# A change to a kernel

A Trainium2 kernel in raw Bass. Each change is traced through the code before it is run; then its result is given, and at the end why.

## The inputs

From the reference program:

~~~python
kernel_name = 'mk_lm_tower_d1_tok_ids1024_r4_3bb9a3'
~~~

The reference program's inputs, by name, type and shape:

~~~text
x: int32 [8, 256]
L0_tok_emb: float32 [7500, 256]
L0_tok_attn_w: float32 [4, 4, 256, 256]
L0_tok_attn_b: float32 [4, 4, 256]
L0_tok_ln_a: float32 [4, 2, 256]
L0_tok_ln_b: float32 [4, 2, 256]
L0_tok_w1: float32 [4, 256, 1024]
L0_tok_b1: float32 [4, 1024]
L0_tok_w2: float32 [4, 1024, 256]
L0_tok_b2: float32 [4, 256]
L0_tok_norm_a: float32 [256]
L0_tok_norm_b: float32 [256]
L0_attn_gamma: float32 [256]
L0_attn_w_qkv: float32 [256, 3072]
L0_attn_w_out: float32 [1024, 256]
L0_attn_pm_k: float32 [16, 16, 64]
L0_attn_pm_v: float32 [16, 16, 64]
L0_ffn_gate_w: float32 [256, 16]
L0_ffn_gate_b: float32 [16]
L0_ffn_ew1: float32 [16, 256, 512]
L0_ffn_ew3: float32 [16, 256, 512]
L0_ffn_ew2: float32 [16, 512, 256]
L0_ffn_sw1: float32 [2, 256, 512]
L0_ffn_sw3: float32 [2, 256, 512]
L0_ffn_sw2: float32 [2, 512, 256]
~~~

## The kernel

This version passes the check below. Parts that the changes do not touch are left out, as marked.

~~~python
import concourse.bass as bass
from concourse import mybir
from contextlib import ExitStack
import numpy as np
F32 = mybir.dt.float32
I32 = mybir.dt.int32
U32 = mybir.dt.uint32
ALU = mybir.AluOpType
ACT = mybir.ActivationFunctionType
AX = mybir.AxisListType
P = 128
B, S, D = 8, 256, 256
NT = S // P
KD = D // P
PAIRS = B // 2
L, H, DK, F, V = 4, 16, 16, 1024, 7500
FT = F // P
TOK_EPS = 1e-6
HEADS2, DH2, PM = 16, 64, 16
INNER = HEADS2 * DH2
# ... lines 21 to 23 left out
E, TOPK, HID, SHARED = 16, 2, 512, 2
N = B * S
CAP = -(-(N * TOPK * 5) // (E * 4))
HT = HID // P
NEG = float(np.finfo(np.float32).min)
C_LNA, C_LNB, C_BQ, C_BK, C_B1, COLS = 0, 4, 8, 10, 12, 20
R_BV, R_BO, R_B2 = 0, 1, 2
BANKS = 4
class Tally:
# ... lines 33 to 40 left out
    def wait(self, eng, n=None, t=None):
        base = self.base if t is None else t * self.per
        eng.wait_ge(self.sem, base + self.credit + (self.n if n is None else n))
    def whole(self):
        assert self.n == self.per, (self.sem, self.n, self.per)
def embed_and_encoder(nc, io, h, wqkv, wout, s_w2):
    ctx = ExitStack()
    with ctx:
        sb = lambda name, shape, dt=F32: ctx.enter_context(nc.sbuf_tensor(name, shape, dt))
        pb = lambda name, shape: ctx.enter_context(nc.psum_tensor(name, shape, F32))
# ... lines 51 to 53 left out
        rows = [sb(f"rows{i}", [P, 3, D]) for i in range(2)]
        wqkvo = [w[:, 0:2048].rearrange("p (t k n) -> p t k n", t=4, k=KD) for w in weights]
        w1 = [w[:, 2048:4096].rearrange("p (k n) -> p k n", k=KD) for w in weights]
        w2 = [w[:, 4096:6144].rearrange("p (k n) -> p k n", k=FT) for w in weights]
        ident = sb("ident", [P, P])
        qmask = sb("qmask", [P, 2])
        half = sb("half", [P, NT])
        idx = sb("idx", [P, B * NT], I32)
        idxf = sb("idxf", [P, B * NT])
        idxn = sb("idxn", [P, B * NT])
        idxu = sb("idxu", [P, B * NT], U32)
        pe_sb = sb("pe_sb", [P, NT, D])
# ... lines 66 to 68 left out
        den = [sb(f"den{a}", [P, NT]) for a in range(2)]
        rstd = [sb(f"rstd{a}", [P, NT]) for a in range(2)]
        yn = [sb(f"yn{a}", [P, NT, D]) for a in range(2)]
# ... lines 72 to 84 stand in the diff
        bank = [pb(f"bank{i}", [P, 512]) for i in range(BANKS)]
        ptp = [pb(f"ptp{i}", [P, 2, NT, P]) for i in range(2)]
# ... lines 87 to 94 stand in the diff
        place = {u: (i % BANKS, i // BANKS) for i, u in enumerate(order)}
        s_const = sem("s_const")
        s_idx = sem("s_idx")
        s_gather = sem("s_gather")
        s_h = sem("s_h")
        s_w = [sem(f"s_w{i}") for i in range(2)]
# ... lines 101 to 109 stand in the diff
        def acquire(pe, t, u):
            b, use = place[u]
            pe.wait_ge(s_free[b], t * USES + use + 1)
# ... lines 113 to 119 left out
        def release(ins, u):
            ins.then_inc(s_free[place[u][0]], 1)
        def evacuated(eng, t, u):
            b, use = place[u]
            eng.wait_ge(s_free[b], t * USES + use + 2)
# ... lines 125 to 131 left out
        def _(sp):
            sp.dma_start(idx[:], io["idx"]).then_inc(s_idx, 16)
            sp.dma_start(pe_sb[:], io["pe"]).then_inc(s_const, 16)
            sp.dma_start(ident[:], io["ident"]).then_inc(s_const, 16)
            sp.dma_start(qmask[:], io["qmask"]).then_inc(s_const, 16)
            for l in range(L):
                if l >= 2:
                    sp.wait_ge(sems["dve_step"], FIRST + names["dve_step"] * (l - 1) * PAIRS)
                sp.dma_start(weights[l % 2][:], io["wtok"][l]).then_inc(s_w[l % 2], 16)
                sp.dma_start(cols[l % 2][:], io["cols"][l]).then_inc(s_w[l % 2], 16)
                sp.dma_start(rows[l % 2][:], io["rows"][l].partition_broadcast(P)).then_inc(s_w[l % 2], 16)
# ... lines 143 to 145 left out
        def _(pool):
            nc.gpsimd.memset(half[:], 0.5).then_inc(sems["sd_ready"], 1)
# ... lines 148 to 151 left out
            pool.wait_ge(sems["sd_ready"], 1)
            T = tallies()
            for l2, lp, p, t in turns(pool):
                for k in range(4):
                    a = k % 2
                    T["var_ready"].wait(pool, k + 1, t)
                    nc.gpsimd.tensor_tensor(sd[a][:], mv[a][:, :, 1], half[:], ALU.pow).then_inc(sems["sd_ready"], 1)
        @block.tensor
        def _(pe):
            pe.wait_ge(s_const, 48)
            for l2, lp, p, t in turns(pe):
# ... lines 163 to 165 left out
                wq, wk, wv, wo = (wqkvo[lp][:, i] for i in range(4))
                def transposed(a, name, src, ready, n):
                    g = acquire(pe, t, (a, name, 0))
                    T[ready].wait(pe, n)
                    for k in range(KD):
                        for i in range(NT):
                            last = pe.transpose(g[:, k * S + i * P:k * S + i * P + P],
                                                src[:, i, k * P:(k + 1) * P], ident[:])
                    filled(last, (a, name, 0))
# ... lines 175 to 188 left out
                def scores(grp):
# ... lines 190 to 193 left out
                    qt, c = (grp % 4) // 2, grp % 2
# ... lines 195 to 204 left out
                def turn_probs(u):
                    a, i = divmod(u, 16)
                    if u >= 2:
                        T["pt_dve" if u % 2 == 0 else "pt_act"].wait(pe, u // 2)
                    evacuated(pe, t, (a, "S", i))
                    for x in range(2):
                        for kb in range(NT):
                            last = pe.transpose(ptp[u % 2][:, x, kb, :], probs[u % 8][:, x, kb * P:(kb + 1) * P], ident[:])
                    last.then_inc(sems["pt_full"], 1)
                def pv(u):
                    a, i = divmod(u, 16)
                    if i == 0:
                        evacuated(pe, t, (a, "v", 0))
# ... lines 218 to 229 stand in the diff
                    evacuated(pe, t, (a, "y2T", 0))
                    for i in range(4):
                        u = (a, "w1", i)
                        g = acquire(pe, t, u)
                        for m in range(2):
                            f = 2 * i + m
                            for k in range(KD):
                                last = pe.matmul(g[:, m * S:(m + 1) * S], w1[lp][:, k, f * P:(f + 1) * P],
                                                 yT[a][:, k, :], start=(k == 0), stop=(k == KD - 1))
                        filled(last, u)
                def ffn_down(a):
                    for i in range(4):
                        evacuated(pe, t, (a, "w1", i))
                    token_major(a, "w2", aT[a], w2[lp], FT)
                if True:
                    transposed(0, "yT", yn[0], "yn_ready", 1)
                    transposed(1, "yT", yn[1], "yn_ready", 2)
                    pe.wait_ge(s_w[lp], l2 * (16 * NLOAD) + 16 * NLOAD)
                    for a in range(2):
                        evacuated(pe, t, (a, "yT", 0))
                        feature_major(a, "q", wq)
                        feature_major(a, "k", wk)
                        token_major(a, "v", yT[a], wv, KD)
                    for grp in range(9):
# ... lines 254 to 262 stand in the diff
                                u = 4 * (grp - 1) + j
                                turn_probs(u)
                                if u >= 2:
# ... lines 266 to 275 stand in the diff
                    ffn_up(1)
                    ffn_down(1)
        @block.scalar
        def _(act):
            for l2, lp, p, t in turns(act):
# ... lines 281 to 283 left out
                def y_out(a, name, ln):
                    u = (a, name, 0)
                    g = take(act, t, u)
                    for k in range(KD):
                        last = nc.scalar.activation(yT[a][:, k, :], g[:, k * S:(k + 1) * S], ACT.Identity,
                                                    scale=cols[lp][:, C_LNA + 2 * ln + k:C_LNA + 2 * ln + k + 1],
                                                    bias=cols[lp][:, C_LNB + 2 * ln + k:C_LNB + 2 * ln + k + 1])
                    release(last, u)
                def exps(u):
                    a, i = divmod(u, 16)
                    un = (a, "S", i)
                    T["max_ready"].wait(act, u + 1)
                    g = bank[place[un][0]]
                    qt, c, j = i // 8, (i // 4) % 2, i % 4
                    for x in range(2):
                        col = qt * H + 8 * c + 2 * j + x
                        last = nc.scalar.activation(probs[u % 8][:, x, :], g[:, x * S:(x + 1) * S], ACT.Exp,
                                                    bias=nmax[a][:, col:col + 1], accum_out=rsum[a][:, col:col + 1])
                    release(last, un)
# ... lines 303 to 312 stand in the diff
                    for m in range(2):
                        f = 2 * i + m
                        last = nc.scalar.activation(aT[a][:, f, :], g[:, m * S:(m + 1) * S], ACT.Relu,
                                                    bias=cols[lp][:, C_B1 + f:C_B1 + f + 1])
                    release(last, u)
                if True:
                    act.wait_ge(s_w[lp], l2 * (16 * NLOAD) + 16 * NLOAD)
                    y_out(0, "yT", 0)
                    y_out(1, "yT", 0)
                    for a in range(2):
                        u = (a, "k", 0)
                        g = take(act, t, u)
                        for m in range(KD):
                            last = nc.scalar.activation(kT[a][:, m, :], g[:, m * S:(m + 1) * S], ACT.Identity,
                                                        bias=cols[lp][:, C_BK + m:C_BK + m + 1])
                        release(last, u)
                    for grp in range(9):
                        for j in range(4):
# ... lines 331 to 343 stand in the diff
        @block.vector
        def _(dve):
# ... lines 346 to 348 left out
            step = sems["dve_step"]
            nc.vector.tensor_copy(idxf[:], idx[:]).then_inc(step, 1)
            dve.wait_ge(step, 1)
            nc.vector.tensor_scalar(idxn[:], idxf[:], 0.0, float(V), ALU.is_lt, ALU.mult).then_inc(step, 1)
            dve.wait_ge(step, 2)
            nc.vector.tensor_tensor(idxf[:], idxf[:], idxn[:], ALU.add).then_inc(step, 1)
            dve.wait_ge(step, 3)
            nc.vector.tensor_scalar(idxn[:], idxf[:], 0.0, float(V - 1), ALU.max, ALU.min).then_inc(step, 1)
# ... lines 357 to 362 stand in the diff
            for l2, lp, p, t in turns(dve):
                T = tallies()
                for x in T.values():
                    x.turn(t)
                T["dve_step"].credit = FIRST
                chain = T["dve_step"]
                def link(ins):
                    chain.up(ins)
                def after():
                    chain.wait(dve)
# ... lines 373 to 375 left out
                def stats_of(a):
# ... lines 377 to 383 left out
                    last.then_inc(sems["var_ready"], 1)
                def normalise(a, k):
                    T["sd_ready"].credit = 1
                    T["sd_ready"].wait(dve, k)
# ... lines 388 to 391 left out
                    for i in range(NT):
                        last = nc.vector.tensor_scalar(yn[a][:, i, :], h[:, 2 * p + a, i, :], mv[a][:, i, 0:1],
                                                       rstd[a][:, i:i + 1], ALU.subtract, ALU.mult)
                    last.then_inc(sems["yn_ready"], 1)
                def q_out(a):
                    u = (a, "q", 0)
                    g = take(dve, t, u)
                    for odd in range(2):
                        for m in range(KD):
                            last = nc.vector.tensor_scalar(qm[a][:, odd, m, :], g[:, m * S:(m + 1) * S],
                                                           cols[lp][:, C_BQ + m:C_BQ + m + 1], qmask[:, odd:odd + 1],
                                                           ALU.add, ALU.mult)
                    release(last, u)
# ... lines 405 to 412 stand in the diff
                    g = take(dve, t, (a, "S", i))
                    qt, c, j = i // 8, (i // 4) % 2, i % 4
                    col = qt * H + 8 * c + 2 * j
                    nc.vector.tensor_reduce(nmax[a][:, col:col + 2], g[:].rearrange("p (x s) -> p x s", x=2),
                                            AX.X, ALU.max, negate=True).then_inc(sems["max_ready"], 1)
# ... lines 418 to 432 stand in the diff
                    ins = nc.vector.tensor_tensor(h[:, 2 * p + a], h[:, 2 * p + a], g[:].rearrange("p (i d) -> p i d", i=NT), ALU.add)
                    release(ins, u)
                    evacuated(dve, t, u)
                    return nc.vector.tensor_tensor(h[:, 2 * p + a], h[:, 2 * p + a],
                                                   rows[lp][:, row:row + 1, :].to_broadcast((P, NT, D)), ALU.add)
                def relu(a, i):
                    u = (a, "w1", i)
                    g = take(dve, t, u)
                    for m in range(2):
                        f = 2 * i + m
                        last = nc.vector.tensor_scalar(aT[a][:, f, :], g[:, m * S:(m + 1) * S],
                                                       cols[lp][:, C_B1 + f:C_B1 + f + 1], 0.0, ALU.add, ALU.max)
                    release(last, u)
                if True:
                    dve.wait_ge(s_w[lp], l2 * (16 * NLOAD) + 16 * NLOAD)
# ... lines 448 to 454 left out
                    for grp in range(9):
                        for j in range(4):
                            if grp < 8:
# ... lines 458 to 465 stand in the diff
                    o_norm(1)
                    relu(0, 2)
                    relu(0, 3)
                    link(residual(1, "wo", R_BO))
                    stats_of(1)
                    normalise(1, 4)
                    link(residual(0, "w2", R_B2))
                    relu(1, 2)
                    relu(1, 3)
                    link(residual(1, "w2", R_B2))
                    chain.whole()
def windowed_attention(nc, io, h, wqkv, wout, s_w2):
    ctx = ExitStack()
    with ctx:
        sb = lambda name, shape, dt=F32: ctx.enter_context(nc.sbuf_tensor(name, shape, dt))
        pb = lambda name, shape: ctx.enter_context(nc.psum_tensor(name, shape, F32))
        sem = lambda name: ctx.enter_context(nc.semaphore(name))
        ident = sb("w_ident", [P, P])
# ... lines 484 to 487 left out
        pmv = sb("pmv", [PM, INNER])
# ... lines 489 to 496 left out
        yn = [sb(f"w_yn{a}", [P, NT, D]) for a in range(2)]
# ... lines 498 to 500 left out
        v = [sb(f"w_v{a}", [P, NT, INNER]) for a in range(2)]
        nmax = [sb(f"w_nmax{a}", [P, NT * HEADS2]) for a in range(2)]
        rsum = [sb(f"w_rsum{a}", [P, NT * HEADS2]) for a in range(2)]
# ... lines 504 to 510 stand in the diff
        ptp = [pb(f"w_ptp{i}", [P, 2, 2, P]) for i in range(2)]
        ops = [pb(f"w_ops{i}", [P, 512]) for i in range(2)]
        order = [(a, "yT", 0) for a in (0, 1)]
        order += [(a, n, i) for a in (0, 1) for n in "qkv" for i in range(4)]
        for g in range(8):
# ... lines 516 to 524 stand in the diff
        s_const = sem("w_const")
# ... lines 526 to 532 stand in the diff
        def tallies(t):
            T = {n: Tally(sems[n], per) for n, per in names.items()}
            for x in T.values():
# ... lines 536 to 547 left out
        def release(ins, u):
            ins.then_inc(s_free[place[u][0]], 1)
        def evacuated(eng, t, u):
            b, use = place[u]
            eng.wait_ge(s_free[b], t * USES + use + 2)
# ... lines 553 to 559 left out
        def _(pool):
            nc.gpsimd.memset(expo[:, 0, :], 0.5).then_inc(sems["sd_ready"], 1)
            nc.gpsimd.memset(expo[:, 1, :], -0.5).then_inc(sems["sd_ready"], 1)
            pool.wait_ge(sems["sd_ready"], 2)
            with pool.Fori(0, PAIRS) as t:
                T = tallies(t)
                for k in range(4):
                    a = k % 2
                    T["var_ready"].wait(pool, k + 1)
                    if k < 2:
                        ins = nc.gpsimd.tensor_tensor(sd[a][:], mv[a][:, :, 1], expo[:, 0, :], ALU.pow)
                    else:
                        ins = nc.gpsimd.tensor_tensor(sd2[a][:], den[a][:], expo[:, 1, :], ALU.pow)
                    ins.then_inc(sems["sd_ready"], 1)
        @block.tensor
        def _(pe):
            pe.wait_ge(s_const, 16 * NCONST)
            pe.wait_ge(s_w2, 32)
            with pe.Fori(0, PAIRS) as t:
                T = tallies(t)
                def y_T(a):
                    u = (a, "yT", 0)
                    g = acquire(pe, t, u)
                    T["yn_ready"].wait(pe, 1 + a)
# ... lines 584 to 621 left out
                def turn_probs(u):
                    a, i = divmod(u, 16)
                    if u >= 2:
                        T["pt_dve" if u % 2 == 0 else "pt_act"].wait(pe, u // 2)
                    evacuated(pe, t, (a, "S", i))
                    for x in range(2):
                        pe.transpose(ptp[u % 2][0:PM, x, 1, :], probs[u % 8][:, x, 0:PM], ident[:])
                        last = pe.transpose(ptp[u % 2][:, x, 0, :], probs[u % 8][:, x, PM:KEYS2], ident[:])
                    last.then_inc(sems["pt_full"], 1)
                def pv(u):
# ... lines 632 to 661 stand in the diff
                                             start=(k == 0), stop=(k == CT - 1))
                    filled(last, u)
                y_T(0)
                y_T(1)
                project(0)
                project(1)
                for grp in range(9):
                    if grp < 8:
# ... lines 670 to 677 stand in the diff
                            turn_probs(u)
                            if u >= 2:
# ... lines 680 to 687 stand in the diff
            act.wait_ge(s_const, 16 * NCONST)
            with act.Fori(0, PAIRS) as t:
                T = tallies(t)
                def y_out(a):
                    u = (a, "yT", 0)
                    g = take(act, t, u)
                    for k in range(KD):
                        last = nc.scalar.activation(yT[a][:, k, :], g[:, k * S:(k + 1) * S], ACT.Copy, scale=gamma[:, k:k + 1])
                    release(last, u)
                def exps(u):
                    a, i = divmod(u, 16)
                    un = (a, "S", i)
                    T["max_ready"].wait(act, u + 1)
# ... lines 701 to 705 left out
                                                    bias=nmax[a][:, col:col + 1], accum_out=rsum[a][:, col:col + 1])
                    release(last, un)
                def copy_pt(u):
# ... lines 709 to 720 stand in the diff
                    for i in range(4):
                        u = (a, "q", i)
                        g = take(act, t, u)
                        release(nc.scalar.activation(qT[a][:, 2 * i:2 * i + 2, :], g[:].rearrange("p (x s) -> p x s", x=2),
                                                     ACT.Copy, scale=float(DH2 ** -0.5)), u)
                    for i in range(2):
                        u = (a, "v", 2 * i)
                        g = take(act, t, u)
                        release(nc.scalar.activation(v[a][:, i, 0:512], g[:], ACT.Copy), u)
                for grp in range(9):
# ... lines 731 to 742 stand in the diff
                nc.vector.memset(scratch[:, i:i + 1], 0.0).then_inc(s_free[i], 1)
            dve.wait_ge(s_const, 16 * NCONST)
            for a in range(2):
                last = nc.vector.tensor_copy(kT[a][:, :, 0, 0:PM], pmk[:, :, 0, :])
                last = nc.vector.tensor_copy(kT[a][:, :, 1, 0:PM], pmk[:, :, 0, :])
            last.then_inc(sems["dve_step"], 1)
            with dve.Fori(0, PAIRS) as t:
                T = tallies(t)
                chain = T["dve_step"]
                chain.credit = FIRST
                T["sd_ready"].credit = 2
                def link(ins):
                    chain.up(ins)
                def after():
                    chain.wait(dve)
# ... lines 758 to 769 left out
                def encoder_norm(a):
                    T["sd_ready"].wait(dve, 1 + a)
# ... lines 772 to 783 left out
                def norms(a):
# ... lines 785 to 788 left out
                    nc.vector.tensor_tensor(den[a][:], den[a][:], mv2[a][:, :, 1], ALU.add).then_inc(sems["var_ready"], 1)
                def normalise(a):
                    T["sd_ready"].wait(dve, 3 + a)
                    for i in range(NT):
                        last = nc.vector.tensor_scalar(yn[a][:, i, :], h[:, 2 * t + a, i, :], mv2[a][:, i, 0:1],
                                                       sd2[a][:, i:i + 1], ALU.subtract, ALU.mult)
                    last.then_inc(sems["yn_ready"], 1)
                def mask_scores(u):
                    a, i = divmod(u, 16)
                    g = take(dve, t, (a, "S", i))
                    gv = g[:, 0:2 * KEYS2].rearrange("p (x s) -> p x s", x=2)
                    link(nc.vector.tensor_tensor(gv, gv, mask[:].to_broadcast((P, 2, KEYS2)), ALU.add))
                def row_max(u):
# ... lines 802 to 805 left out
                    nc.vector.tensor_reduce(nmax[a][:, base:base + 3:2], g[:, 0:2 * KEYS2].rearrange("p (x s) -> p x s", x=2),
                                            AX.X, ALU.max, negate=True).then_inc(sems["max_ready"], 1)
                def copy_pt(u):
# ... lines 809 to 824 stand in the diff
                    release(nc.vector.tensor_tensor(h[:, 2 * t + a], h[:, 2 * t + a], g[:].rearrange("p (i d) -> p i d", i=NT), ALU.add), u)
                for a in range(2):
                    stats_of(a, mv).then_inc(sems["var_ready"], 1)
# ... lines 828 to 833 left out
                for a in range(2):
                    for i in range(4):
                        u = (a, "k", i)
                        g = take(dve, t, u)
                        release(nc.vector.tensor_copy(kT[a][:, 2 * i:2 * i + 2, :, PM:],
                                                      g[:].rearrange("p (x w s) -> p x w s", x=2, w=2)), u)
                    for i in range(2):
                        u = (a, "v", 2 * i + 1)
                        g = take(dve, t, u)
                        release(nc.vector.tensor_copy(v[a][:, i, 512:], g[:]), u)
                for grp in range(9):
                    for j in range(4):
                        if grp < 8:
                            mask_scores(4 * grp + j)
                            row_max(4 * grp + j)
                        if grp >= 1 and j % 2:
# ... lines 850 to 855 stand in the diff
                residual(1)
                chain.whole()
class Ring:
    def __init__(self, banks, full, free, order):
        assert len(order) % len(banks) == 0
        self.banks, self.full, self.free = banks, full, free
        self.uses = len(order) // len(banks)
        self.place = {u: (i % len(banks), i // len(banks)) for i, u in enumerate(order)}
# ... lines 864 to 873 left out
    def release(self, ins, u):
        ins.then_inc(self.free[self.place[u][0]], 1)
    def evacuated(self, eng, t, u):
        b, use = self.place[u]
        eng.wait_ge(self.free[b], t * self.uses + use + 2)
# ... lines 879 to 885 left out
def mixture(nc, io, h):
# ... lines 887 to 889 left out
    with ExitStack() as ctx:
        sb = lambda name, shape, dt=F32: ctx.enter_context(nc.sbuf_tensor(name, shape, dt))
        x_all = sb("x_all", [P, T16, D])
        ident = sb("m_ident", [P, P])
# ... lines 894 to 907 left out
def gate(nc, io, h, x_all, xT, ident, zeros, XS, YS, s_zero, shared, s_shared, keys, pick, wsel):
    ctx = ExitStack()
    T16 = B * NT
    with ctx:
        sb = lambda name, shape, dt=F32: ctx.enter_context(nc.sbuf_tensor(name, shape, dt))
# ... lines 913 to 938 left out
        PER, FIRST = 8, 0
        block = ctx.enter_context(nc.Block())
        @block.sync
        def _(sp):
            sp.dma_start(ident[:], io["ident"]).then_inc(s_const, 16)
# ... lines 944 to 980 left out
        def _(act):
            with act.Fori(0, PAIRS) as t:
                for a in range(2):
                    g = ring.take(act, t, (a, "xT"))
                    gv = g[:].rearrange("p (k s) -> p k s", k=KD)
# ... lines 986 to 990 left out
        def _(dve):
# ... lines 992 to 994 left out
            with dve.Fori(0, PAIRS) as t:
# ... lines 996 to 1005 left out
                for a in range(2):
# ... lines 1007 to 1015 left out
                    nc.vector.tensor_scalar(ve[a][:], mv[a][:, :, 1], LN_EPS, None, ALU.add).then_inc(s_var, 1)
# ... lines 1017 to 1058 left out
def shared_and_slots(nc, io, h, xT, ident, shared, s_shared, keys, pick, slot_u):
# ... lines 1060 to 1062 left out
    with ctx:
        sb = lambda name, shape, dt=F32: ctx.enter_context(nc.sbuf_tensor(name, shape, dt))
        sem = lambda name: ctx.enter_context(nc.semaphore(name))
        same = sb("same", [P, P])
        before = sb("before", [P, P])
# ... lines 1068 to 1088 left out
        w1 = [shared[:, e, 0:KD * HID].rearrange("p (k n) -> p k n", k=KD) for e in range(SHARED)]
        w3 = [shared[:, e, KD * HID:2 * KD * HID].rearrange("p (k n) -> p k n", k=KD) for e in range(SHARED)]
        w2 = [shared[:, e, 2 * KD * HID:].rearrange("p (k n) -> p k n", k=HT) for e in range(SHARED)]
# ... lines 1092 to 1097 left out
        UP = SHARED * HT
        order = [(a, "up", i) for a in (0, 1) for i in range(UP)] + [(0, "down", 0), (1, "down", 0)]
        ring = Ring(banks, [sem(f"s_full{i}") for i in range(NB)], [sem(f"s_free{i}") for i in range(NB)], order)
# ... lines 1101 to 1110 left out
        def _(pe):
# ... lines 1112 to 1117 left out
            with pe.Fori(0, PAIRS) as t:
                step = 0
                for a in range(2):
                    for i in range(UP):
# ... lines 1122 to 1130 left out
                        if i % 2:
                            step += 1
                            pe.wait_ge(s_cnt, t * PER_TURN + step)
# ... lines 1134 to 1166 left out
        def _(dve):
# ... lines 1168 to 1179 left out
            FIRST = do.n
            LINKS = 3
            with dve.Fori(0, PAIRS) as t:
                step = 0
                for a in range(2):
                    for i in range(UP):
# ... lines 1186 to 1189 left out
                        if i % 2:
# ... lines 1191 to 1193 left out
                            dve.wait_ge(s_tot, t * PER_TURN + step)
                            nc.vector.tensor_scalar(passed[:], sps[:, 0:1], float(CAP) - 0.5, -1.0, ALU.is_gt, ALU.mult).then_inc(s_step, 1)
# ... lines 1196 to 1210 left out
            nc.vector.tensor_scalar(gt[:], kT[:], found[:].bitcast(F32), None, ALU.is_gt, ALU.add, accum_out=cnt[:]).then_inc(s_tail, 1)
# ... lines 1212 to 1235 left out
            nc.vector.tensor_scalar(slots[:], run[:], float(E * CAP), None, ALU.add).then_inc(s_tail, 1)
# ... lines 1237 to 1242 left out
def experts(nc, io, h, x_all, ident, XS, YS, s_zero, wsel, slot_u):
    ctx = ExitStack()
    T16 = B * NT
    RT = -(-CAP // P)
    ROWS = [min(P, CAP - i * P) for i in range(RT)]
    FULL = CAP // P
    with ctx:
        sb = lambda name, shape, dt=F32: ctx.enter_context(nc.sbuf_tensor(name, shape, dt))
        sem = lambda name: ctx.enter_context(nc.semaphore(name))
        we = [sb(f"we{a}", [P, 6 * HID]) for a in range(2)]
        w1 = [w[:, 0:KD * HID].rearrange("p (k n) -> p k n", k=KD) for w in we]
        w3 = [w[:, KD * HID:2 * KD * HID].rearrange("p (k n) -> p k n", k=KD) for w in we]
        w2 = [w[:, 2 * KD * HID:].rearrange("p (k n) -> p k n", k=HT) for w in we]
        rows = [sb(f"xrows{a}", [P, RT, D]) for a in range(2)]
# ... lines 1257 to 1264 left out
        order = [(a, "xT", k) for a in (0, 1) for k in range(KD)]
        order += [(a, "up", i) for a in (0, 1) for i in range(2 * HT)]
        order += [(a, "down", i) for a in (0, 1) for i in range(2)]
        ring = Ring(banks, [sem(f"e_full{i}") for i in range(NB)], [sem(f"e_free{i}") for i in range(NB)], order)
# ... lines 1269 to 1271 left out
        s_back = [sem(f"e_back{s}") for s in range(B)]
        block = ctx.enter_context(nc.Block())
        @block.sync
        def _(sp):
            def load(e, a):
                sp.dma_start(we[a][:], io["experts"][e].rearrange("e p n -> p (e n)")).then_inc(s_we[a], 16)
                src = XS.rearrange("(e r) d -> e r d", e=E)[e]
                sp.dma_start(rows[a][:, 0:FULL, :], src[:, 0:FULL * P, :].rearrange("e (i p) d -> p (e i) d", p=P)).then_inc(s_rows[a], 16)
                sp.dma_start(rows[a][0:ROWS[-1], FULL, :], src[:, FULL * P:, :].rearrange("e r d -> (e r) d")).then_inc(s_rows[a], 16)
# ... lines 1281 to 1334 left out
        def _(act):
# ... lines 1336 to 1357 left out
            act.wait_ge(s_out, 16 * B)
# ... lines 1359 to 1394 left out
        sb = lambda name, shape: ctx.enter_context(nc.sbuf_tensor(name, shape, F32))
# ... lines 1396 to 1403 left out
def layout(x):
# ... lines 1405 to 1410 left out
    aw, w1, w2 = cut(g["L0_tok_attn_w"]), cut(g["L0_tok_w1"]), cut(g["L0_tok_w2"])
# ... lines 1412 to 1459 left out
~~~

## The check

Each version is built for the chip and then run in the instruction-level simulator with its race detector on. The run must end, and the outputs must be finite and agree with the reference within bounds. A version can fail by a data race, a semaphore race, a deadlock, NaN or inf, wrong values, a read of memory that it has not written, or a refusal by the build. The simulator fills memory that was never written with NaN and refuses most reads of bytes that still belong to an earlier tile.

## Change 1, to the kernel above

~~~diff
--- before.py
+++ after.py
@@ -72,13 +72,14 @@
         yT = [sb(f"yT{a}", [P, KD, S]) for a in range(2)]
         qm = [sb(f"qm{a}", [P, 2, KD, S]) for a in range(2)]
         kT = [sb(f"kT{a}", [P, KD, S]) for a in range(2)]
-        v = [sb(f"v{a}", [P, NT, D]) for a in range(2)]
+        v = [sb(f"v{a}", [P, NT, H // 2, 2, 2 * DK]) for a in range(2)]
         nmax = [sb(f"nmax{a}", [P, NT * H]) for a in range(2)]
         rsum = [sb(f"rsum{a}", [P, NT * H]) for a in range(2)]
         rinv = [sb(f"rinv{a}", [P, NT * H]) for a in range(2)]
         probs = [sb(f"probs{i}", [P, 2, S]) for i in range(8)]
         pts = [sb(f"pts{i}", [P, 2, NT, P]) for i in range(4)]
-        o = [sb(f"o{a}", [P, NT, D]) for a in range(2)]
+        rb = [sb(f"rb{a}", [P, NT, H, DK]) for a in range(2)]
+        rT = [sb(f"rT{a}", [P, KD, S]) for a in range(2)]
         oT = [sb(f"oT{a}", [P, KD, S]) for a in range(2)]
         aT = [sb(f"aT{a}", [P, FT, S]) for a in range(2)]
         scratch = sb("scratch", [P, BANKS + 1])
@@ -87,8 +88,8 @@
         ops = [pb(f"ops{a}", [P, 512]) for a in range(2)]
         order = ([(a, "yT", 0) for a in (0, 1)] + [(a, n, 0) for a in (0, 1) for n in "qkv"]
                  + [(u // 16, "S", u % 16) for u in range(32)]
-                 + [(0, "oT", 0), (0, "wo", 0), (0, "y2T", 0)] + [(0, "w1", i) for i in range(4)]
-                 + [(1, "oT", 0), (1, "wo", 0), (0, "w2", 0), (1, "y2T", 0)]
+                 + [(0, "rT", 0), (0, "wo", 0), (1, "rT", 0), (0, "y2T", 0)] + [(0, "w1", i) for i in range(4)]
+                 + [(1, "wo", 0), (0, "w2", 0), (1, "y2T", 0)]
                  + [(1, "w1", i) for i in range(4)] + [(1, "w2", 0)])
         USES = len(order) // BANKS
         assert len(order) % BANKS == 0
@@ -101,9 +102,9 @@
         s_full = [sem(f"s_full{i}") for i in range(BANKS)]
         s_free = [sem(f"s_free{i}") for i in range(BANKS)]
         NLOAD = 3
-        FIRST = 4 + B
+        FIRST = 4 + 2 + B
         names = dict(yn_ready=4, max_ready=32, pt_full=32, pt_act=16, pt_dve=16, o_full=2,
-                     o_ready=2, var_ready=4, sd_ready=4, dve_step=26)
+                     rb_ready=2, oT_ready=2, var_ready=4, sd_ready=4, dve_step=26)
         sems = {n: sem(n) for n in names}
         def tallies():
             return {n: Tally(sems[n], per) for n, per in names.items()}
@@ -218,12 +219,11 @@
                     if u >= 30:
                         T["pt_dve" if u % 2 == 0 else "pt_act"].wait(pe, u // 2 + 1)
                     qt, c, j = i // 8, (i // 4) % 2, i % 4
+                    out = ops[a][32 * j:32 * j + 32, c * S + qt * P:c * S + (qt + 1) * P]
                     for x in range(2):
-                        hd = 8 * c + 2 * j + x
                         for kb in range(NT):
-                            last = pe.matmul(ops[a][:, (qt * H + hd) * DK:(qt * H + hd + 1) * DK],
-                                             pts[u % 4][:, x, kb, :], v[a][:, kb, hd * DK:(hd + 1) * DK],
-                                             start=(kb == 0), stop=(kb == NT - 1))
+                            last = pe.matmul(out, v[a][:, kb, 4 * c + j, x, :], pts[u % 4][:, x, kb, :],
+                                             start=(x == 0 and kb == 0), stop=(x == 1 and kb == NT - 1))
                     if i == 15:
                         last.then_inc(sems["o_full"], 1)
                 def ffn_up(a):
@@ -254,9 +254,9 @@
                         if grp < 8:
                             scores(grp)
                         if grp == 7:
-                            transposed(0, "oT", o[0], "o_ready", 1)
+                            transposed(0, "rT", rb[0][:].rearrange("p i n d -> p i (n d)"), "rb_ready", 1)
                         if grp == 8:
-                            evacuated(pe, t, (0, "oT", 0))
+                            T["oT_ready"].wait(pe, 1)
                             token_major(0, "wo", oT[0], wo, KD)
                         if grp >= 1:
                             for j in range(4):
@@ -266,10 +266,10 @@
                                     pv(u - 2)
                     pv(30)
                     pv(31)
+                    transposed(1, "rT", rb[1][:].rearrange("p i n d -> p i (n d)"), "rb_ready", 2)
                     transposed(0, "y2T", yn[0], "yn_ready", 3)
                     ffn_up(0)
-                    transposed(1, "oT", o[1], "o_ready", 2)
-                    evacuated(pe, t, (1, "oT", 0))
+                    T["oT_ready"].wait(pe, 2)
                     token_major(1, "wo", oT[1], wo, KD)
                     ffn_down(0)
                     transposed(1, "y2T", yn[1], "yn_ready", 4)
@@ -303,10 +303,10 @@
                 def copy_pt(u):
                     T["pt_full"].wait(act, u + 1)
                     nc.scalar.activation(pts[u % 4][:], ptp[u % 2][:], ACT.Copy).then_inc(sems["pt_act"], 1)
-                def o_out(a):
-                    u = (a, "oT", 0)
+                def r_out(a):
+                    u = (a, "rT", 0)
                     g = take(act, t, u)
-                    release(nc.scalar.activation(oT[a][:], g[:], ACT.Copy), u)
+                    release(nc.scalar.activation(rT[a][:], g[:], ACT.Copy), u)
                 def relu(a, i):
                     u = (a, "w1", i)
                     g = take(act, t, u)
@@ -331,13 +331,13 @@
                             if grp < 8:
                                 exps(4 * grp + j)
                             if grp == 7 and j == 1:
-                                o_out(0)
+                                r_out(0)
                             if grp >= 1 and j % 2:
                                 copy_pt(4 * (grp - 1) + j)
+                    r_out(1)
                     y_out(0, "y2T", 1)
                     relu(0, 0)
                     relu(0, 1)
-                    o_out(1)
                     y_out(1, "y2T", 1)
                     relu(1, 0)
                     relu(1, 1)
@@ -357,6 +357,8 @@
             dve.wait_ge(step, 4)
             nc.vector.tensor_copy(idxu[:], idxn[:]).then_inc(s_idx, 1)
             dve.wait_ge(s_const, 48)
+            for a in range(2):
+                nc.vector.memset(v[a][:], 0.0).then_inc(step, 1)
             for s in range(B):
                 dve.wait_ge(s_gather, 16 * NT * B)
                 nc.vector.tensor_tensor(h[:, s], h[:, s], pe_sb[:], ALU.add).then_inc(step, 1)
@@ -405,8 +407,12 @@
                 def v_out(a):
                     u = (a, "v", 0)
                     g = take(dve, t, u)
-                    last = nc.vector.tensor_tensor(v[a][:], g[:].rearrange("p (i d) -> p i d", i=NT),
-                                                   rows[lp][:, R_BV:R_BV + 1, :].to_broadcast((P, NT, D)), ALU.add)
+                    gv = g[:].rearrange("p (i n x d) -> p i n x d", i=NT, x=2, d=DK)
+                    bv = rows[lp][:, R_BV, :].rearrange("p (n x d) -> p n x d", x=2, d=DK)
+                    for i in range(NT):
+                        for x in range(2):
+                            last = nc.vector.tensor_tensor(v[a][:, i, :, x, x * DK:(x + 1) * DK], gv[:, i, :, x, :],
+                                                           bv[:, :, x, :], ALU.add)
                     release(last, u)
                 def row_max(u):
                     a, i = divmod(u, 16)
@@ -418,15 +424,17 @@
                 def copy_pt(u):
                     T["pt_full"].wait(dve, u + 1)
                     nc.vector.tensor_copy(pts[u % 4][:], ptp[u % 2][:]).then_inc(sems["pt_dve"], 1)
-                def o_norm(a):
+                def recips(a):
                     evacuated(dve, t, (a, "S", 15))
                     link(nc.vector.reciprocal(rinv[a][:], rsum[a][:]))
                     after()
+                    nc.vector.tensor_copy(rb[a][:], rinv[a][:].rearrange("p (i n x) -> p i n x", i=NT, x=1)
+                                          .to_broadcast((P, NT, H, DK))).then_inc(sems["rb_ready"], 1)
+                def o_norm(a):
+                    evacuated(dve, t, (a, "rT", 0))
                     T["o_full"].wait(dve, a + 1)
-                    nc.vector.tensor_tensor(o[a][:].rearrange("p i (n d) -> p (i n) d", d=DK),
-                                            ops[a][:].rearrange("p (n d) -> p n d", d=DK),
-                                            rinv[a][:].rearrange("p (n x) -> p n x", x=1).to_broadcast((P, NT * H, DK)),
-                                            ALU.mult).then_inc(sems["o_ready"], 1)
+                    nc.vector.tensor_tensor(oT[a][:].rearrange("p k s -> p (k s)"), ops[a][:],
+                                            rT[a][:].rearrange("p k s -> p (k s)"), ALU.mult).then_inc(sems["oT_ready"], 1)
                 def residual(a, name, row):
                     u = (a, name, 0)
                     g = take(dve, t, u)
@@ -458,8 +466,11 @@
                                 row_max(4 * grp + j)
                             if grp >= 1 and j % 2:
                                 copy_pt(4 * (grp - 1) + j - 1)
-                        if grp == 6:
+                        if grp == 5:
+                            recips(0)
+                        if grp == 7:
                             o_norm(0)
+                    recips(1)
                     link(residual(0, "wo", R_BO))
                     stats_of(0)
                     normalise(0, 3)
@@ -504,7 +515,8 @@
         rinv = [sb(f"w_rinv{a}", [P, NT * HEADS2]) for a in range(2)]
         probs = [sb(f"w_probs{i}", [P, 2, KEYS2]) for i in range(8)]
         pts = [sb(f"w_pts{i}", [P, 2, 2, P]) for i in range(4)]
-        o = [sb(f"w_o{i}", [P, INNER // 2]) for i in range(2)]
+        rb = [sb(f"w_rb{i}", [P, 8, DH2]) for i in range(2)]
+        rT = [sb(f"w_rT{i}", [P, 4, P]) for i in range(2)]
         oT = [sb(f"w_oT{a}", [P, CT, S]) for a in range(2)]
         scratch = sb("w_scratch", [P, BANKS + 1])
         bank = [pb(f"w_bank{i}", [P, 512]) for i in range(BANKS)]
@@ -516,9 +528,9 @@
             order += [(g // 4, "S", 4 * (g % 4) + j) for j in range(4)]
             if g == 7:
                 order += [(0, "wo", 0)]
-            if g >= 3:
-                order += [((g - 3) // 4, "oT", (g - 3) % 4)]
-        order += [(1, "oT", 1), (1, "oT", 2), (1, "oT", 3), (1, "wo", 0)]
+            if g >= 2:
+                order += [((g - 2) // 4, "rT", (g - 2) % 4)]
+        order += [(1, "rT", 2), (1, "rT", 3), (1, "wo", 0)]
         USES = len(order) // BANKS
         assert len(order) % BANKS == 0
         place = {u: (i % BANKS, i // BANKS) for i, u in enumerate(order)}
@@ -526,7 +538,7 @@
         s_full = [sem(f"w_full{i}") for i in range(BANKS)]
         s_free = [sem(f"w_free{i}") for i in range(BANKS)]
         names = dict(yn_ready=2, max_ready=32, pt_full=32, pt_act=16, pt_dve=16, o_full=8,
-                     o_ready=8, var_ready=4, sd_ready=4, dve_step=66)
+                     rb_ready=8, oT_ready=8, var_ready=4, sd_ready=4, dve_step=66)
         sems = {n: sem("w_" + n) for n in names}
         FIRST = 1
         NCONST = 6
@@ -632,30 +644,30 @@
                     a, i = divmod(u, 16)
                     grp = u // 4
                     if u % 4 == 0 and grp >= 2:
-                        T["o_ready"].wait(pe, grp - 1)
+                        T["oT_ready"].wait(pe, grp - 1)
                     if u >= 30:
                         T["pt_dve" if u % 2 == 0 else "pt_act"].wait(pe, u // 2 + 1)
                     w, j = (grp % 4) // 2, u % 4
                     for x in range(2):
                         hl = 4 * (j // 2) + 2 * x + j % 2
                         hd = 8 * (grp % 2) + hl
-                        out = ops[grp % 2][:, hl * DH2:(hl + 1) * DH2]
-                        pe.matmul(out, pts[u % 4][:, x, 0, :], v[a][:, w, hd * DH2:(hd + 1) * DH2], start=True, stop=False)
-                        last = pe.matmul(out, pts[u % 4][0:PM, x, 1, :], pmv[:, hd * DH2:(hd + 1) * DH2], start=False, stop=True)
+                        m = hl // 2
+                        out = ops[grp % 2][64 * (j % 2):64 * (j % 2) + 64, m * P:(m + 1) * P]
+                        pe.matmul(out, v[a][:, w, hd * DH2:(hd + 1) * DH2], pts[u % 4][:, x, 0, :], start=True, stop=False)
+                        last = pe.matmul(out, pmv[:, hd * DH2:(hd + 1) * DH2], pts[u % 4][0:PM, x, 1, :], start=False, stop=True)
                     if j == 3:
                         last.then_inc(sems["o_full"], 1)
-                def o_T(grp):
-                    u = (grp // 4, "oT", grp % 4)
+                def r_T(grp):
+                    u = (grp // 4, "rT", grp % 4)
                     g = acquire(pe, t, u)
-                    T["o_ready"].wait(pe, grp + 1)
+                    T["rb_ready"].wait(pe, grp + 1)
                     for m in range(4):
-                        last = pe.transpose(g[:, m * P:(m + 1) * P], o[grp % 2][:, m * P:(m + 1) * P], ident[:])
+                        last = pe.transpose(g[:, m * P:(m + 1) * P], rb[grp % 2][:, 2 * m:2 * m + 2, :], ident[:])
                     filled(last, u)
                 def project_out(a):
                     u = (a, "wo", 0)
                     g = acquire(pe, t, u)
-                    for i in range(4):
-                        evacuated(pe, t, (a, "oT", i))
+                    T["oT_ready"].wait(pe, 4 * (a + 1))
                     for i in range(NT):
                         for k in range(CT):
                             last = pe.matmul(g[:, i * D:(i + 1) * D], oT[a][:, k, i * P:(i + 1) * P], wout[:, k, :],
@@ -670,8 +682,8 @@
                         scores(grp)
                     if grp == 7:
                         project_out(0)
-                    if grp >= 3:
-                        o_T(grp - 3)
+                    if grp >= 2:
+                        r_T(grp - 2)
                     if grp >= 1:
                         for j in range(4):
                             u = 4 * (grp - 1) + j
@@ -680,8 +692,7 @@
                                 pv(u - 2)
                 pv(30)
                 pv(31)
-                o_T(6)
-                o_T(7)
+                r_T(7)
                 project_out(1)
         @block.scalar
         def _(act):
@@ -709,12 +720,10 @@
                     T["pt_full"].wait(act, u + 1)
                     nc.scalar.activation(pts[u % 4][0:PM, :, 1, :], ptp[u % 2][0:PM, :, 1, :], ACT.Copy)
                     nc.scalar.activation(pts[u % 4][:, :, 0, :], ptp[u % 2][:, :, 0, :], ACT.Copy).then_inc(sems["pt_act"], 1)
-                def o_out(grp):
-                    a, w, half = grp // 4, (grp % 4) // 2, grp % 2
-                    u = (a, "oT", grp % 4)
+                def r_out(grp):
+                    u = (grp // 4, "rT", grp % 4)
                     g = take(act, t, u)
-                    release(nc.scalar.activation(oT[a][:, 4 * half:4 * half + 4, w * P:(w + 1) * P],
-                                                 g[:].rearrange("p (m s) -> p m s", m=4), ACT.Copy), u)
+                    release(nc.scalar.activation(rT[grp % 2][:], g[:].rearrange("p (m s) -> p m s", m=4), ACT.Copy), u)
                 y_out(0)
                 y_out(1)
                 for a in range(2):
@@ -731,12 +740,11 @@
                     for j in range(4):
                         if grp < 8:
                             exps(4 * grp + j)
-                        if grp >= 3 and j == 1:
-                            o_out(grp - 3)
+                        if grp >= 2 and j == 1:
+                            r_out(grp - 2)
                         if grp >= 1 and j % 2:
                             copy_pt(4 * (grp - 1) + j)
-                o_out(6)
-                o_out(7)
+                r_out(7)
         @block.vector
         def _(dve):
             for i in range(BANKS):
@@ -809,16 +817,20 @@
                     T["pt_full"].wait(dve, u + 1)
                     nc.vector.tensor_copy(pts[u % 4][0:PM, :, 1, :], ptp[u % 2][0:PM, :, 1, :])
                     nc.vector.tensor_copy(pts[u % 4][:, :, 0, :], ptp[u % 2][:, :, 0, :]).then_inc(sems["pt_dve"], 1)
-                def o_norm(grp):
+                def recips(grp):
                     a, i = grp // 4, grp % 4
                     evacuated(dve, t, (a, "S", 4 * i + 3))
                     link(nc.vector.reciprocal(rinv[a][:, 8 * i:8 * i + 8], rsum[a][:, 8 * i:8 * i + 8]))
                     after()
+                    nc.vector.tensor_copy(rb[grp % 2][:], rinv[a][:, 8 * i:8 * i + 8].rearrange("p (n x) -> p n x", x=1)
+                                          .to_broadcast((P, 8, DH2))).then_inc(sems["rb_ready"], 1)
+                def o_norm(grp):
+                    a, w, half = grp // 4, (grp % 4) // 2, grp % 2
+                    evacuated(dve, t, (a, "rT", grp % 4))
                     T["o_full"].wait(dve, grp + 1)
-                    nc.vector.tensor_tensor(o[grp % 2][:].rearrange("p (n d) -> p n d", d=DH2),
-                                            ops[grp % 2][:].rearrange("p (n d) -> p n d", d=DH2),
-                                            rinv[a][:, 8 * i:8 * i + 8].rearrange("p (n x) -> p n x", x=1).to_broadcast((P, 8, DH2)),
-                                            ALU.mult).then_inc(sems["o_ready"], 1)
+                    nc.vector.tensor_tensor(oT[a][:, 4 * half:4 * half + 4, w * P:(w + 1) * P],
+                                            ops[grp % 2][:].rearrange("p (m s) -> p m s", m=4), rT[grp % 2][:],
+                                            ALU.mult).then_inc(sems["oT_ready"], 1)
                 def residual(a):
                     u = (a, "wo", 0)
                     g = take(dve, t, u)
@@ -850,6 +862,8 @@
                             copy_pt(4 * (grp - 1) + j - 1)
                     if grp >= 2:
                         o_norm(grp - 2)
+                    if grp >= 1:
+                        recips(grp - 1)
                     if grp == 7:
                         residual(0)
                 o_norm(7)
~~~

### Trace

**Step 1. Hunks in order.**
- Encoder tiles: `v` becomes `[P, NT, 8, 2, 32]`; `o` gives way to `rb` and `rT`.
- `order`: the `oT` units become `rT`, and (1,"rT",0) moves ahead of (0,"y2T",0).
- `FIRST` gains 2; `o_ready` splits into `rb_ready` and `oT_ready`.
- `pv`: `v` becomes stationary, `pts` moving, output 32 partitions at 32j.
- PE, ACT: `oT` transposes and copies become `rT`; PE waits on `oT_ready`.
- DVE: two memsets of `v`, strided `v_out`, `recips`, new `o_norm`.
- Windowed block: the same idea with 64-partition outputs, `rb`, `rT`, `r_T`, `r_out`, a new `order`, and r_T one group earlier.

**Step 2. Space.** The encoder grows by 2 x 2048 B for `v` and 2 x 2048 B for `rT`, 8 KiB in all; `rb` is as large as `o`. The windowed block grows by 4 KiB for `rT`. Some allocations are left out, so no total is formed; the printed tiles sum to roughly 185 KiB with the shared weights guessed, below the 208 KiB the Trainium skill's SBUF page gives. PSUM stays at 4 + 2 + 2 banks.

**Step 3. Encoder `order`.** Length is 2+6+32+4+4+3+4+1 = 56, so USES = 14. Indices: S at 8..39, rT0 40 (bank 0), wo0 41 (bank 1), rT1 42 (bank 2), y2T0 43, w1 of a=0 44..47, wo1 48, w2 49, y2T1 50, w1 of a=1 51..54, w2 55. PE issues rT0 in grp 7 after `scores(7)`, wo0 in grp 8, then rT1, y2T0, four w1, wo1, w2, y2T1: the list's order.

**Step 4. Does an encoder wait close a cycle?** rT0 needs index 36 (u=28) freed; ACT does `exps(28)` and `exps(29)` before `r_out(0)`. It needs `rb_ready` 1, from `recips(0)` after DVE grp 5, which waits for S15, freed in grp 3. DVE `o_norm(0)` after grp 7 waits for `r_out(0)` and for `o_full` 1, raised by pv(15) in PE grp 5. DVE's copy_pt(24) and (26) in grp 7 need turn_probs of PE grp 7, which precede PE's wait `T["oT_ready"].wait(pe, 1)` in grp 8. No cycle.

At the tail, `recips(1)` precedes `residual(0, "wo")`. PE's rT1 needs index 38 free (exps(30)) and `rb_ready` 2. ACT runs `r_out(1)` before `y_out(0,"y2T",1)`, as PE fills them. w1(0,2), index 46, needs rT1 freed by `r_out(1)`. `oT_ready` 2 comes from `o_norm(1)`, ahead of DVE's relu(0,2) and needing only rT1 and pv(31). wo1, 48, needs 44, freed by ACT relu(0,0). w1(1,1), 52, needs wo1's residual; w1(1,2), 53, needs w2's residual; DVE does both before relu(1,2). The tail runs through.

**Step 5. Counters.** `step` gets 4 from the index chain, 2 from memsets and B from adds: FIRST = 14 agrees, and the SP wait uses FIRST. `recips` links once per a, as `o_norm` did, so 26 stands. `rb_ready` and `oT_ready` each rise twice per turn.

**Step 6. Is the padded `v` written before PE reads it?** The unwritten halves would be NaN; the memsets cover the whole tile. The first turn's `after()` waits include the FIRST credit, so they follow both memsets. PE reads after `evacuated(pe, t, (a, "v", 0))`, downstream of DVE's release. `v_out` writes only columns x*16..x*16+15 of slot x, so the zeros survive later turns.

**Step 7. Encoder mathematics and operands.** For pair 4c+j, x=0 fills rows 32j..32j+15 and adds zero below, x=1 the reverse; one group of four matmuls with `start` only on the first. The PSUM page says `first_mm` clears bits over the bank and the written quadrants; earlier groups in that quadrant are finished, so clearing harms nothing. Output start partitions 0, 32, 64, 96 are the column tiles the TensorE page allows. Row 32j+16x+d of chunk c is feature 128c+32j+16x+d, and column c*256+qt*128+s fits `oT` as [k, s]. `rb` repeats rinv column i*16+n over d; its transpose gives head 8k+row//16 at the same place. `o_norm` has one PSUM input and one SBUF input. The layout agrees.

**Step 8. Encoder reuse.** Next turn's pv writes `ops` after PE's waits on `oT_ready` 1 and 2. `rb[a]` is rewritten after `o_norm` waited for rT freed. `rT[a]` is rewritten by ACT only after PE's transpose, which waits on a DVE copy queued behind the earlier `o_norm`. `oT[a]` is rewritten after the wo residual.

**Step 9. Windowed `order`.** Length 2+24+32+1+6+3 = 68, USES 17. rT0 is 38, after S of group 2 at 34..37; rT1 43, rT2 48, rT3 53, rT4 58, wo0 63, rT5 64, rT6 65, rT7 66, wo1 67. PE's order is r_T(grp-2) in grps 2..8, project_out(0) before r_T(5), then r_T(7) and project_out(1): equal. rT0 needs 34 (exps(8), done before r_out(0) at j=1); rT5 needs 60 (exps(29), likewise); wo1 needs wo0, freed by DVE grp 7's `residual(0)`.

**Step 10. Windowed waits.** r_T(g) in PE iteration g+2 needs `recips(g)`, at the end of DVE iteration g+1 behind `o_norm(g-1)`. That needs r_T(g-1) and pv(4g-1), both in PE iteration g+1, so PE never waits ahead. Middle trip: pv(16) in PE iteration 5 waits `oT_ready` 3, from `o_norm(2)` in DVE iteration 4. project_out(0) in iteration 7 needs `o_norm(3)`, DVE iteration 5. Last: `o_norm(6)` and `recips(7)` in iteration 8, then `o_norm(7)`; `r_out(7)` stands after ACT's loop. Eight of each counter, no cycle.

**Step 11. Two-deep `rT` and `rb`.** Can `r_out(g)` overwrite `rT[g%2]` while `o_norm(g-2)` reads it? `r_out(g)` takes r_T(g), which waits for the `recips(g)` copy; that copy is later on DVE's strict FIFO than `o_norm(g-2)`. Can `recips(g)` overwrite `rb[g%2]` before r_T(g-2) reads it? `o_norm(g-2)` already waited for that unit to be evacuated. Both are ordered.

**Step 12. Windowed layout and operand shapes.** m = hl//2 and j%2 = hl%2, so row 64*(hl%2)+d in chunk m is feature hl*64+d; `oT` index 4*half+m matches. Each group is two consecutive matmuls, K=128 then K=16, output at partition 0 or 64. `rb[grp % 2][:, 2 * m:2 * m + 2, :]` goes to a transpose as [128, 2, 64], 128 contiguous elements; the other block flattens first. The data are right; whether the builder compares dimensions rather than element counts is not printed.

**Step 13. Weighing.** No fault follows from the printed lines. The riskiest new access is the two-deep `rT`, closed by `T["rb_ready"].wait(pe, grp + 1)`; the remaining doubt is the builder's view of the unflattened transpose operand and of the column tile at 96. The forecast is a pass.

Verdict before the run: it passes the check (chance of passing: 82 in 100).

### Result

The version passed the check.

## Why change 1 passed

A near version deadlocked:

~~~text
DeadlockException: Deadlock detected!
simulate(): machine quiescent with 10 timeline(s) still parked — deadlock:
  Core 0: PE waits for ACT, ACT waits for PE.
  The program has branches, so an instruction said to be still to come may never run.
  Core 0: PE is stuck at I-3547 (RegisterAlu, just before kernel.py:665): w_free0 (Sem131) is 16 and must be >= 17. ACT I-3705 (Activation, kernel.py:706) adds 1 on each pass of its loop, and ACT is stuck in that loop at I-3951; 16 more instructions would add to it.
[cut]
~~~

From that version to this one:

~~~diff
--- before.py
+++ after.py
@@ -741,5 +741,5 @@
                         if grp < 8:
                             exps(4 * grp + j)
-                        if grp >= 2 and j == 0:
+                        if grp >= 2 and j == 1:
                             r_out(grp - 2)
                         if grp >= 1 and j % 2:
~~~

The tightest place is the windowed block's (0,"rT",...) / (1,"rT",...) units sharing four banks with the score units. In `order`, `(0, "wo", 0)` enters at index 63, ahead of that group's rT, so rT5 is index 64: bank 0, use 16. Its previous tenant is index 60, u=29, freed by `exps(29)`, which ACT runs at j=1 of grp 7. For rT0 to rT4 the previous tenant is the first score unit of the group (u=8, 12, 16, 20, 24), freed at j=0.

`if grp >= 2 and j == 1:` puts `r_out(5)` after `exps(29)`, so PE can acquire the bank and fill it.

With `j == 0`, ACT waits in `r_out(5)` for a bank that PE may fill only after the later `exps(29)`. The message fits: `w_free0` must reach 17, which is use 16 plus 1 at t=0, and it stands at 16: the initial memset plus fifteen releases. PE waits for ACT and ACT for PE. That the parked ACT instruction is the `take` in `r_out(5)` is likely; the message does not name the unit.

The deciding rule, that a bank's next fill needs its previous release while ACT works in program order, comes from the code and message; the Trainium skill's ScalarE queue is strict FIFO.

The trace in hindsight. The forecast was right. Step 9 decided it: "rT5 needs 60 (exps(29), likewise)", with "likewise" pointing to the exps standing before `r_out` at j=1; that is exactly the line on which the near version differs. Step 13 ranked the two-deep `rT` as riskiest, while the near version shows the j=1 position to be the narrow margin; that was closed in step 9 but not weighed. Step 2 rested on a guess for the shared weights, and step 9 on a windowed `acquire` and `take` whose bodies are left out. The pass settles, for this build, the unflattened transpose operand, the column tile at partition 96 and the space; it settles nothing about the chip.

To carry over. When units of a bank ring are reordered or moved earlier, compute each moved unit's previous tenant and, where the engine draining the new unit also releases that tenant, check that it does so earlier in its own program; test every trip, since one extra unit such as wo0 shifts the phase.
